# A change to a kernel

A Trainium2 kernel in raw Bass. Each change is traced through the code before it is run; then its result is given, and at the end why.

## The inputs

From the reference program:

~~~python
kernel_name = 'mk_xattn_ffn_d2_seqx_r8_6b820c'
~~~

The reference program's inputs, by name, type and shape:

~~~text
x: float32 [8, 128, 128]
ctx_1024: float32 [8, 128, 128]
mask_BxS2_bk0: bool [8, 128]
L0_xattn_ln_x_w: float32 [128]
L0_xattn_ln_x_b: float32 [128]
L0_xattn_ln_l_w: float32 [128]
L0_xattn_ln_l_b: float32 [128]
L0_xattn_Wq: float32 [128, 512]
L0_xattn_Wkv: float32 [128, 1024]
L0_xattn_q_scale: float32 [64]
L0_xattn_k_scale: float32 [64]
L0_xattn_Wo: float32 [512, 128]
L0_xattn_ln_o_w: float32 [128]
L0_xattn_ln_o_b: float32 [128]
L0_ffn_qweights: int32 [6, 128, 128]
L0_ffn_scales: float32 [6, 128, 8]
L0_ffn_biases: float32 [6, 128]
L0_ffn_lora_a: float32 [6, 32, 128]
L0_ffn_lora_b: float32 [6, 128, 32]
L0_ffn_ln_gamma: float32 [3, 128]
L0_ffn_ln_beta: float32 [3, 128]
L1_xattn_W_qa: float32 [8, 128, 128]
L1_xattn_b_qa: float32 [8, 128]
L1_xattn_W_ka: float32 [8, 128, 128]
L1_xattn_b_ka: float32 [8, 128]
L1_xattn_W_va: float32 [8, 128, 128]
L1_xattn_b_va: float32 [8, 128]
L1_xattn_W_qt: float32 [8, 128, 128]
L1_xattn_b_qt: float32 [8, 128]
L1_xattn_W_kt: float32 [8, 128, 128]
L1_xattn_b_kt: float32 [8, 128]
L1_xattn_W_vt: float32 [8, 128, 128]
L1_xattn_b_vt: float32 [8, 128]
L1_xattn_W_o: float32 [8, 128, 128]
L1_xattn_b_o: float32 [8, 128]
L1_xattn_W_ffn: float32 [8, 128, 128]
L1_xattn_b_ffn: float32 [8, 128]
L1_xattn_gamma: float32 [8, 128]
L1_xattn_beta: float32 [8, 128]
L1_xattn_gating_factor: float32 [8]
L1_ffn_w_gate: float32 [352, 128]
L1_ffn_w_up: float32 [352, 128]
L1_ffn_w_down: float32 [128, 352]
~~~

## The kernel

This version passes the check below. Parts that the changes do not touch are left out, as marked.

~~~python
import math
from contextlib import ExitStack
import numpy as np
import concourse.bass as bass
from concourse import mybir
from concourse.alu_op_type import AluOpType as ALU
F32, F32R, BF16 = mybir.dt.float32, mybir.dt.float32r, mybir.dt.bfloat16
ACT = mybir.ActivationFunctionType
AX = mybir.AxisListType
P = 128
B = 8
D = 128
H = 8
DH0 = 64
DH1 = D // H
# ... lines 16 to 40 left out
def build(nc, x, ctx, mask, wq, wkv, wo, qweights, qscales, lora_a, lora_b, vecs, ropebias, w1, gating,
          w_gate, w_up, w_down, consts, out):
    es = ExitStack()
    with es:
# ... lines 45 to 56 left out
        ident = cst[:, C_ID:C_ID + P]
# ... lines 58 to 62 left out
        x_rows = sb("x_rows", [P, B, D])
        c_rows = sb("c_rows", [P, B, D])
        wq_s = sb("wq_s", [P, H * DH0])
        wkv_s = sb("wkv_s", [P, 2 * H * DH0])
        wo_s = sb("wo_s", [P, PAIRS, D])
# ... lines 68 to 73 left out
        bc = sb("bc", [P, 10, P])
        BC_B1, BC_LNOW, BC_LNOB, BC_BVA, BC_BO, BC_BFFN = 0, 3, 4, 5, 7, 8
# ... lines 76 to 85 left out
        cn = sb("cn", [P, 2, D])
        xl = sb("xl", [P, 2, D])
# ... lines 88 to 109 left out
        y_rows = sb("y_rows", [P, B, D])
        qw_i = qkn[0][:, :, :].rearrange("p a b -> p (a b)")[:, 0:NLIN * D].bitcast(mybir.dt.int32)\
            .rearrange("p (l d) -> p l d", l=NLIN)
        qw_s = sb("qw_s", [P, NLIN, D // GROUP])
# ... lines 114 to 116 left out
        lbT = sb("lbT", [RANK, NLIN, D])
        wffn = sb("wffn", [P, NLIN, D])
        w1_s = qkn[1][:, :, :].rearrange("p a b -> p (a b)")[:, 0:8 * D].rearrange("p (m d) -> p m d", m=8)
        w1T = sb("w1T", [P, 8, D])
        w1rot = sb("w1rot", [P, 4, D])
        gate = sb("gate", [P, 1])
        NWG = 6 * D + FF
# ... lines 124 to 126 left out
        wdT = sb("wdT", [P, 3, D])
# ... lines 128 to 130 left out
        hT = big1[:, 0:1024]
# ... lines 132 to 137 left out
        rows_n = big1[:, 6144:7168].rearrange("p (b d) -> p b d", b=B)
# ... lines 139 to 160 left out
        R = [pb(f"ring{i}", 512) for i in range(2)]
        S = [pb(f"scores{c}", 1024) for c in range(2)]
        O = [pb(f"outs{i}", 512) for i in range(2)]
        banks = [R[0][:, :], R[1][:, :], S[0][:, 0:512], S[0][:, 512:1024], S[1][:, 0:512],
                 S[1][:, 512:1024], O[0][:, :], O[1][:, :]]
        ld = {n: sem(f"ld_{n}") for n in ("cst", "ctx", "x", "vec", "bc", "mask", "wkv", "wq", "wo", "ffn",
                                          "lora", "w1", "fp4")}
        stored = sem("stored")
        vchain = sem("vchain")
# ... lines 170 to 224 left out
        rows_ready = sem("rows_ready")
# ... lines 226 to 233 left out
        hrows_ps = sem("hrows_ps")
        x2_ready = sem("x2_ready")
# ... lines 236 to 240 left out
        rope_sum = sem("rope_sum")
# ... lines 242 to 267 left out
        def _(sp):
# ... lines 269 to 274 left out
            sp.dma_start(x_rows[:, :, :], x_src).then_inc(ld["x"], 16)
# ... lines 276 to 289 left out
            for t in range(B):
                sp.wait_ge(out_rdy, t + 1)
                sp.dma_start(out[t, :, :], x_rows[:, t, :]).then_inc(stored, 16)
            sp.wait_ge(stored, 16 * B)
        @block.gpsimd
        def _(pool):
# ... lines 296 to 312 left out
            def scale_qk(t, par):
                pool.wait_ge(A.xposed, count(t - 2, 2, 3))
                nc.gpsimd.tensor_tensor(
                    qkn[par][:, :, :].rearrange("p k (h d) -> p (k h) d", d=DH0),
                    raw[:, t, :, :].rearrange("p k (h d) -> p (k h) d", d=DH0),
                    rn[:, t, :].unsqueeze(2).broadcast_to([P, 3 * H, DH0]), ALU.mult).then_inc(A.input_ready, 1)
# ... lines 319 to 326 left out
            pool.wait_ge(ld["bc"], 64)
            nc.gpsimd.tensor_tensor(x_rows[:, :, :], x_rows[:, :, :],
                                    bc[:, BC_LNOB, :].unsqueeze(1).broadcast_to([P, B, P]), ALU.add)\
# ... lines 330 to 348 left out
            nc.gpsimd.memset(w4[FF - 2 * P:P, 0:6 * D].rearrange("p (k c i) -> p k c i", k=2, c=3)[:, :, 2, :], 0.0)\
# ... lines 350 to 372 left out
            def stage_q(t, par, k):
                pool.wait_ge(C.shifted, count(t - 2, 1, 2))
                kind = 2 * k + 1
                nc.gpsimd.tensor_tensor(
                    qblk[par][kind].rearrange("p (h n) -> p h n", h=H),
                    q_hl[:, kind, bass.ds(t * P, P)].unsqueeze(1).broadcast_to([P, H, P]),
                    headmask.unsqueeze(2).broadcast_to([P, H, P]), ALU.mult).then_inc(q_lower, 1)
# ... lines 380 to 393 left out
            pool.wait_ge(rows_ready, 2)
            nc.gpsimd.tensor_tensor(x3b, rows_n, bc[:, BC_BO, :].unsqueeze(1).broadcast_to([P, B, P]), ALU.add)\
# ... lines 396 to 420 left out
        def _(act):
# ... lines 422 to 426 left out
            for k, (row, n) in enumerate(((R_BIAS, 1), (R_BIAS + 2, 1), (R_BIAS + 4, 1), (R_LNOW, 6))):
                act.dma_start(bc[:, k:k + n, :], vecs[row:row + n, :].partition_broadcast(P)).then_inc(ld["bc"], 16)
# ... lines 429 to 436 left out
            def save_v(t, half):
                act.wait_ge(projected, count(t, (1, 4)[half], 5))
                nc.scalar.activation(
                    v0[:, t, half, 0:H * V0].rearrange("p (h n) -> p h n", n=V0)[:, :, 0:DH0],
                    banks[(3, 6)[half]].rearrange("p (h d) -> p h d", d=DH0), ACT.Copy).then_inc(v_saved, 1)
# ... lines 442 to 458 left out
            nc.scalar.activation(w1T[:, QA:KT, :], banks[2][:, 0:3 * D], ACT.Copy)
            nc.scalar.activation(w1T[:, KT, :], banks[2][:, 3 * D:4 * D], ACT.Copy, scale=gate[:, :])
            nc.scalar.activation(w1T[:, VA:WF + 1, :], banks[3], ACT.Copy).then_inc(prep_a, 1)
            act.wait_ge(prep_ps, 3)
            nc.scalar.activation(lbT[:, 0:4, :], banks[6][0:RANK, :], ACT.Copy)
            nc.scalar.activation(lbT[:, 4:6, :], banks[7][0:RANK, 0:2 * D], ACT.Copy).then_inc(prep_a, 1)
# ... lines 465 to 472 left out
            def hi_k(t, par, half):
                act.wait_ge(A.xposed, count(t, 1 + half, 3))
                act.wait_ge(A.shifted, count(t - 2, 1, 2))
                nc.scalar.activation(kT_hi[par][:, :, half * P:(half + 1) * P],
                                     R[1 - half][:, :].rearrange("p (k n) -> p k n", n=P), ACT.Copy,
                                     scale=kscol[:, :]).then_inc(A.hi_ready, 1)
            def hi_q(t, par):
                act.wait_ge(A.xposed, count(t, 0, 3))
                for e in range(2):
                    rows = slice(64 * e, 64 * e + 64)
                    last = nc.scalar.activation(qz_hi[par][rows, :, e, :],
                                                R[0][rows, :].rearrange("p (k n) -> p k n", n=P), ACT.Copy)
# ... lines 485 to 489 left out
            def outT(a, t, cols):
                act.wait_ge(a.oT_ps, count(t))
                act.wait_ge(a.y_ps, count(t - 1))
                nc.scalar.activation(oT[:, 0:cols // P, :], R[1][:, 0:cols], ACT.Copy).then_inc(a.oT_ready, 1)
            def save_y(t):
                act.wait_ge(A.y_ps, count(t))
                nc.scalar.activation(y_rows[:, t, :], R[1][:, 0:D], ACT.Copy).then_inc(A.y_ready, 1)
# ... lines 497 to 509 left out
            nc.scalar.activation(wffn[:, 0:4, :], banks[4], ACT.Copy)
            nc.scalar.activation(wffn[:, 4:6, :], banks[5][:, 0:2 * D], ACT.Copy).then_inc(prep_a, 1)
# ... lines 512 to 514 left out
            attend0(0, 0, False, True)
            with act.Fori(0, B // 2 - 1) as i:
                attend0(2 * i + 1, 1, True, True)
                attend0(2 * i + 2, 0, True, True)
            attend0(B - 1, 1, True, False)
            outT(A, B - 1, 512)
            save_y(B - 1)
            def hidden_transposed(g):
                for t in (2 * g, 2 * g + 1):
                    act.wait_ge(hqT_ps, t + 1)
                    if t >= 2:
                        act.wait_ge(dn_ps, t - 1)
                    nc.scalar.activation(hqT[t % 2][:, 0:2 * P], R[t % 2][:, 0:2 * P], ACT.Copy)
                    nc.scalar.activation(hqT[t % 2][0:CW[2], 2 * P:3 * P], R[t % 2][0:CW[2], 2 * P:3 * P],
                                         ACT.Copy).then_inc(hqT_rdy, 1)
            def rows_transposed(n, dst, scale=1.0, bias=0.0):
                act.wait_ge(rowsT_ps, n)
                for g in range(2):
                    last = nc.scalar.activation(dst[:, g * 512:(g + 1) * 512], R[g][:, :], ACT.Identity, bias=bias,
                                                scale=scale)
                last.then_inc(rowsT, 1)
            def upper(n):
                w, g = ROTATIONS[n]
                act.wait_ge(rope_sum, n + 1)
                src = rope_t[n // 4][2 * (n % 2)]
                if w in (KA, KT):
                    m = (KA, KT).index(w)
                    dst = k_hl[:, 4 * g:4 * g + 4, 2 * m, :]
                    nc.scalar.activation(dst.bitcast(F32R), src.rearrange("p (b n) -> p b n", n=P), ACT.Copy)
                    nc.scalar.activation(k_bf[:, m, g * 512:(g + 1) * 512], src, ACT.Copy).then_inc(rope_hi, 1)
                else:
                    nc.scalar.activation(q_hl[:, 2 * (QA, QT).index(w), g * 512:(g + 1) * 512].bitcast(F32R), src,
                                         ACT.Copy).then_inc(rope_hi, 1)
            act.wait_ge(ctxT_ps, 1)
            for g in range(2):
                last = nc.scalar.activation(ctxT[:, g * 512:(g + 1) * 512], banks[2 + g], ACT.Copy)
            last.then_inc(ctxT_rdy, 1)
            rows_transposed(1, hT)
            for blk in range(3):
                for g in range(2):
                    n = 2 * blk + g + 1
                    act.wait_ge(upT_ps, n)
                    nc.scalar.activation(gT[g], banks[4 + g], ACT.Gelu, bias=vcol[:, R_BETA + blk:R_BETA + blk + 1],
                                         scale=vcol[:, R_GAMMA + blk:R_GAMMA + blk + 1]).then_inc(gelu, 1)
                for g in range(2):
                    act.wait_ge(down_ps, 2 * blk + g + 1)
                    nc.scalar.activation(hT[:, g * 512:(g + 1) * 512], banks[6 + g], ACT.Identity,
# ... lines 562 to 567 stand in the diff
                upper(n)
            act.wait_ge(w4T_ps, 1)
            for k in range(2):
                for c, width in enumerate(CW):
                    nc.scalar.activation(wguT[:, k, c * P:c * P + width], banks[2 + k][:, c * P:c * P + width], ACT.Copy)
            for c, width in enumerate(CW):
                last = nc.scalar.activation(wdT[0:width, c, :], R[0][0:width, c * P:(c + 1) * P], ACT.Copy)
            last.then_inc(w4T_rdy, 1)
            def narrow_q(t, par, k):
                act.wait_ge(C.scored, count(t - 2, 3, 4))
                act.wait_ge(q_spread, count(t, k, 2))
                nc.scalar.activation(q_bf[par][:, k, :, :].rearrange("p h n -> p (h n)"),
                                     qblk[par][2 * k].bitcast(F32), ACT.Copy).then_inc(q_narrow, 1)
            def transposed_z(t, par):
                act.wait_ge(C.oT_ps, count(t + 1))
                act.wait_ge(zff_ps, count(t - 2))
                nc.scalar.activation(zT[par], R[1][:, P:2 * P], ACT.Identity, bias=vcol[:, R_B1:R_B1 + 1],
                                     scale=vcol[:, R_G1:R_G1 + 1]).then_inc(zT_ready, 1)
            def attend1(t, par, behind, more):
                if more >= 1:
                    narrow_q(t + 1, 1 - par, 1)
                exponentials(C, t, 0, 0.0)
                if behind >= 2:
                    transposed_z(t - 2, par)
                if behind >= 1:
                    outT(C, t - 1, P)
                exponentials(C, t, 1, 0.0)
                if more >= 2:
                    narrow_q(t + 2, par, 0)
            narrow_q(0, 0, 0)
            narrow_q(0, 0, 1)
            upper(6)
            narrow_q(1, 1, 0)
            upper(7)
            attend1(0, 0, 0, 2)
            attend1(1, 1, 1, 2)
            with act.Fori(1, B // 2 - 1) as i:
                attend1(2 * i, 0, 2, 2)
                attend1(2 * i + 1, 1, 2, 2)
            attend1(B - 2, 0, 2, 1)
            attend1(B - 1, 1, 2, 0)
            def rows_quantized(g):
                act.wait_ge(xqT_ps, g + 1)
                nc.scalar.activation(xqT[g], R[g][:, :], ACT.Copy).then_inc(xqT_rdy, 1)
            def silus(t):
                act.wait_ge(gu_ps, t + 1)
                nc.scalar.activation(sil[t % 2], banks[2 + 2 * (t % 2)][:, 0:FF], ACT.Silu).then_inc(silu, 1)
            rows_quantized(0)
            transposed_z(B - 2, 0)
# ... lines 617 to 634 left out
        def _(dve):
# ... lines 636 to 642 left out
            nc.vector.tensor_copy(ident_bf[:, :], ident)
# ... lines 644 to 646 left out
            nc.vector.tensor_scalar(mask_f[:, :], mask_u8[:, :], MASKED, -MASKED, ALU.mult, ALU.add)
            dve.wait_ge(zeroed, 1)
            nc.vector.tensor_scalar(maskrow[0:1, :, 0:P], maskr_u8[:, :].rearrange("o (b t) -> o b t", b=B),
                                    MASKED, -MASKED, ALU.mult, ALU.add)
# ... lines 651 to 669 left out
            nc.vector.tensor_scalar(vpe[:, 0:B], mv[:, 0:B, 1], EPS, None, ALU.add).then_inc(statd, 1)
            dve.wait_ge(prep_a, 1)
            link(nc.vector.tensor_scalar(gate[:, :], gate[:, :], 1.0, None, ALU.add))
            nc.vector.reciprocal(gate[:, :], gate[:, :]).then_inc(prep_v, 1)
            dve.wait_ge(ld["x"], 16)
            for t in range(B, 2 * B):
                last = nc.vector.bn_stats(stat[:, t, :], x_rows[:, t - B, :])
# ... lines 677 to 680 left out
            nc.vector.tensor_scalar(vpe[:, B:2 * B], mv[:, B:2 * B, 1], 1.0 + EPS, EPS * EPS, ALU.mult, ALU.add)\
                .then_inc(statd, 1)
            dve.wait_ge(ld["ffn"], 32)
            link(nc.vector.tensor_scalar(w_deq, qw_i, 1.0 / 7.5, -1.0, ALU.mult, ALU.add))
            nc.vector.tensor_tensor(w_deq.rearrange("p l (g c) -> p (l g) c", c=GROUP),
                                    w_deq.rearrange("p l (g c) -> p (l g) c", c=GROUP),
                                    qw_s[:, :, :].rearrange("p l g -> p (l g)").unsqueeze(2)
                                    .broadcast_to([P, NLIN * D // GROUP, GROUP]), ALU.mult).then_inc(prep_v, 1)
# ... lines 689 to 696 left out
            def normalize(t, par):
# ... lines 698 to 700 left out
                nc.vector.tensor_scalar(xl[:, par, :], x_rows[:, t, :], mv[:, t + B, 0:1], rstd[:, bass.ds(t + B, 1)],
                                        ALU.subtract, ALU.mult).then_inc(ln_ready, 1)
            def save_qk(t, k):
                dve.wait_ge(squared, count(t, k, 3))
                nc.vector.tensor_copy(raw[:, t, k, :], banks[(2, 4, 5)[k]]).then_inc(copied, 1)
                nc.vector.tensor_reduce(ssq[:, t, k * H:(k + 1) * H],
                                        sq[:, k * 512:(k + 1) * 512].rearrange("p (h d) -> p h d", d=DH0),
                                        axis=AX.X, op=ALU.add).then_inc(summed, 1)
# ... lines 709 to 743 left out
            def max_operand(a, t, par):
                dve.wait_ge(a.maxT, count(t))
                dve.wait_ge(a.shifted, count(t - 2, 1, 2))
                nc.vector.tensor_tensor(mblk[par][0:H, :, :],
                                        R[1][0:H, 0:P].unsqueeze(1).broadcast_to([H, 4, P]),
                                        cst[0:H, C_M4:C_M4 + 4].unsqueeze(2).broadcast_to([H, 4, P]),
                                        ALU.mult).then_inc(a.mblk_ready, 1)
            def divide(a, t, g, dh):
# ... lines 752 to 756 left out
                nc.vector.tensor_tensor(
                    o_rows[:, 4 * g * dh:4 * (g + 1) * dh].rearrange("p (h d) -> p h d", d=dh), heads[:, :, 0:dh],
                    rden[:, 4 * g:4 * g + 4].unsqueeze(2).broadcast_to([P, 4, dh]), ALU.mult).then_inc(a.divided, 1)
            def moments(src, at, tiles, eps_scale=1.0):
                for t in range(tiles):
                    last = nc.vector.bn_stats(stat[:, at + t, :], src[:, t, :])
                link(last)
                for t in range(tiles):
                    last = nc.vector.bn_aggr(mv[:, at + t, :], stat[:, at + t, :])
                link(last)
                nc.vector.tensor_scalar(vpe[:, at:at + tiles], mv[:, at:at + tiles, 1], EPS, None, ALU.add)\
                    .then_inc(statd, 1)
            def normalized(n, dst, src, at, tiles):
                dve.wait_ge(powed, n)
                for t in range(tiles):
                    last = nc.vector.tensor_scalar(dst[:, t, :], src[:, t, :], mv[:, at + t, 0:1],
                                                   rstd[:, at + t:at + t + 1], ALU.subtract, ALU.mult)
                return last
            def along(v, tiles=B):
                return v.unsqueeze(1).broadcast_to([P, tiles, P])
            def quantize_levels(src, n, between=None):
# ... lines 778 to 780 left out
                spread = lambda v: v[:, 0:blocks].unsqueeze(2).broadcast_to([P, blocks, GROUP])
# ... lines 782 to 791 left out
                link(nc.vector.tensor_tensor(sum_, ratio, step, ALU.add))
# ... lines 793 to 796 left out
            def levels_scaled(dst, levels, n):
                as_blocks = lambda v: v.rearrange("p (b c) -> p b c", c=GROUP)
                return nc.vector.tensor_tensor(
                    as_blocks(dst), as_blocks(levels),
                    sc4[:, 0:n // GROUP].unsqueeze(2).broadcast_to([P, n // GROUP, GROUP]), ALU.mult)
# ... lines 802 to 807 left out
            def y_variance(t, par):
                dve.wait_ge(y_moments, count(t, 1, 3))
                nc.vector.tensor_scalar(vpe[:, bass.ds(t, 1)], mv[:, par, 1:2], EPS, None, ALU.add).then_inc(y_moments, 1)
            def residual(t, par):
                nc.vector.scalar_tensor_tensor(out=y_rows[:, t, :], in0=y_rows[:, t, :], scalar=mv[:, par, 0:1],
                                               in1=bc[:, BC_LNOW, :], op0=ALU.subtract, op1=ALU.mult)\
# ... lines 814 to 816 left out
                nc.vector.scalar_tensor_tensor(out=x_rows[:, t, :], in0=y_rows[:, t, :],
                                               scalar=rstd[:, bass.ds(t, 1)], in1=x_rows[:, t, :], op0=ALU.mult,
                                               op1=ALU.add).then_inc(x_moments, 1)
            def x_sums(t, par):
                nc.vector.bn_stats(stat[:, 2 + par, :], x_rows[:, t, :]).then_inc(x_moments, 1)
            def x_mean(t, par):
                nc.vector.bn_aggr(mv[:, 2 + par, :], stat[:, 2 + par, :]).then_inc(x_moments, 1)
            def x_variance(t, par):
                dve.wait_ge(x_moments, count(t, 3, 5))
                nc.vector.tensor_scalar(vpe[:, bass.ds(t + B, 1)], mv[:, 2 + par, 1:2], EPS, None, ALU.add)\
                    .then_inc(x_moments, 1)
            def x_rows_normed(t, par):
                dve.wait_ge(x_powed, count(t))
                nc.vector.tensor_scalar(y_rows[:, t, :], x_rows[:, t, :], mv[:, 2 + par, 0:1], rstd[:, bass.ds(t + B, 1)],
# ... lines 831 to 869 left out
            dve.wait_ge(ld["bc"], 64)
# ... lines 871 to 905 left out
            for k in range(4):
                dve.wait_ge(v1_ps, k + 1)
                last = nc.vector.tensor_tensor(
                    v1[:, 2 * k:2 * k + 2, :, 0:H * V1].rearrange("p b c (h n) -> p (b c) h n", n=V1)[:, :, :, 0:DH1],
                    banks[4 + k].rearrange("p (c h d) -> p c h d", c=4, d=DH1),
                    bc[:, BC_BVA:BC_BVA + 2, :].rearrange("p c (h d) -> p c h d", d=DH1).unsqueeze(1)
                    .broadcast_to([P, 2, 2, H, DH1]), ALU.add)
                last.then_inc(v1_rdy, 1)
            as4 = lambda v: v.rearrange("p (b n) -> p b n", n=P)
            def rotation(n):
                w, g = ROTATIONS[n]
                cos, sin = (2, 3) if w in (KA, KT) else (0, 1)
                t0, t1 = rope_t[n // 4][2 * (n % 2)], rope_t[n // 4][2 * (n % 2) + 1]
                straight, turned = rope_banks(n)
                dve.wait_ge(rope_ps, n + 1)
                if n >= 2:
                    dve.wait_ge(rope_rdy, n - 1)
                nc.vector.scalar_tensor_tensor(out=as4(t0), in0=as4(banks[straight]),
                                               scalar=vcol[:, R_BQA + w:R_BQA + w + 1],
                                               in1=along(rope[:, cos, :], 4), op0=ALU.add, op1=ALU.mult)
                link(nc.vector.scalar_tensor_tensor(out=as4(t1), in0=as4(banks[turned]), scalar=rbcol[:, w:w + 1],
                                                    in1=along(rope[:, sin, :], 4), op0=ALU.add, op1=ALU.mult))
                nc.vector.tensor_tensor(t0, t0, t1, ALU.add).then_inc(rope_sum, 1)
            def rotation_parts(n):
                w, g = ROTATIONS[n]
                m = (KA, KT, QA, QT).index(w)
                t0 = rope_t[n // 4][2 * (n % 2)]
                dve.wait_ge(rope_hi, n + 1)
                if m < 2:
                    hi, lo = k_hl[:, 4 * g:4 * g + 4, 2 * m, :], k_hl[:, 4 * g:4 * g + 4, 2 * m + 1, :]
                    nc.vector.tensor_tensor(lo.bitcast(F32R), as4(t0), hi, ALU.subtract).then_inc(rope_rdy, 1)
                else:
                    hi = q_hl[:, 2 * (m - 2), g * 512:(g + 1) * 512]
                    lo = q_hl[:, 2 * (m - 2) + 1, g * 512:(g + 1) * 512]
                    nc.vector.tensor_tensor(lo.bitcast(F32R), t0, hi, ALU.subtract).then_inc(rope_rdy, 1)
            for blk in range(3):
                for g in range(2):
                    n = 2 * blk + g + 1
                    dve.wait_ge(up_ps, n)
                    moments(banks[2 + g].rearrange("p (t d) -> p t d", d=D), 4 * g, 4)
                for g in range(2):
                    n = 2 * blk + g + 1
                    rows = banks[2 + g].rearrange("p (t d) -> p t d", d=D)
                    if n > 2:
                        dve.wait_ge(upT_ps, n - 2)
                    normalized(2 + n, yn[g].rearrange("p (t d) -> p t d", d=D), rows, 4 * g, 4).then_inc(up_norm, 1)
                if blk:
                    rotation_parts(blk - 1)
# ... lines 954 to 967 stand in the diff
            rotation(4)
            rotation(5)
            rotation_parts(4)
            rotation_parts(5)
            def spread_q(t, par, k):
                dve.wait_ge(C.shifted, count(t - 2, k, 2))
                nc.vector.tensor_tensor(
                    qblk[par][2 * k].rearrange("p (h n) -> p h n", h=H),
                    q_hl[:, 2 * k, bass.ds(t * P, P)].unsqueeze(1).broadcast_to([P, H, P]),
                    headmask.unsqueeze(2).broadcast_to([P, H, P]), ALU.mult).then_inc(q_spread, 1)
            def save_z(t):
                dve.wait_ge(C.y_ps, count(t))
                nc.vector.tensor_tensor(z_rows[:, t, :], R[1][:, 0:D], x3b[:, t, :], ALU.add).then_inc(C.y_ready, 1)
            def z_sums(t, par):
                nc.vector.bn_stats(stat[:, par, :], z_rows[:, t, :]).then_inc(z_moments, 1)
            def z_mean(t, par):
                nc.vector.bn_aggr(mv[:, par, :], stat[:, par, :]).then_inc(z_moments, 1)
            def z_variance(t, par):
                dve.wait_ge(z_moments, count(t, 1, 3))
                nc.vector.tensor_scalar(vpe[:, bass.ds(t, 1)], mv[:, par, 1:2], EPS, None, ALU.add).then_inc(z_moments, 1)
            def z_normalized(t, par):
                dve.wait_ge(z_powed, count(t))
                dve.wait_ge(C.oT_ps, count(t - 1))
                nc.vector.tensor_scalar(zn[par], z_rows[:, t, :], mv[:, par, 0:1], rstd[:, bass.ds(t, 1)],
                                        ALU.subtract, ALU.mult).then_inc(z_normed, 1)
            def x4_biased(t):
                dve.wait_ge(zff_ps, count(t))
                nc.vector.tensor_tensor(z_rows[:, t, :], R[1][:, D:2 * D], bc[:, BC_BFFN, :], ALU.add)\
                    .then_inc(x4_moments, 1)
            def x4_added(t):
                dve.wait_ge(x4_moments, count(t, 0, 5))
                nc.vector.scalar_tensor_tensor(out=x_rows[:, t, :], in0=z_rows[:, t, :], scalar=0.0,
                                               in1=x_rows[:, t, :], op0=ALU.max, op1=ALU.add).then_inc(x4_moments, 1)
            def x4_sums(t, par):
                nc.vector.bn_stats(stat[:, 2 + par, :], x_rows[:, t, :]).then_inc(x4_moments, 1)
            def x4_mean(t, par):
                nc.vector.bn_aggr(mv[:, 2 + par, :], stat[:, 2 + par, :]).then_inc(x4_moments, 1)
            def x4_variance(t, par):
                dve.wait_ge(x4_moments, count(t, 3, 5))
                nc.vector.tensor_copy(means[:, bass.ds(t, 1)], mv[:, 2 + par, 0:1])
                nc.vector.tensor_scalar(vpe[:, bass.ds(t + B, 1)], mv[:, 2 + par, 1:2], EPS, None, ALU.add)\
                    .then_inc(x4_moments, 1)
            def attend1_vecs(t, par, behind, more):
                if more >= 2:
                    spread_q(t + 2, par, 0)
                maximum(C, t + 1, 1 - par, 0)
                if behind >= 1:
                    save_z(t - 1)
                if behind >= 2:
                    x4_biased(t - 2)
                if behind >= 1:
                    dve.wait_ge(C.y_ready, count(t - 1))
                maximum(C, t + 1, 1 - par, 1)
                if behind >= 1:
                    z_sums(t - 1, 1 - par)
                if behind >= 2:
                    x4_added(t - 2)
                    dve.wait_ge(x4_moments, count(t - 2, 1, 5))
                if behind >= 1:
                    dve.wait_ge(z_moments, count(t - 1, 0, 3))
                maximum(C, t + 1, 1 - par, 2)
                if behind >= 1:
                    z_mean(t - 1, 1 - par)
                if behind >= 2:
                    x4_sums(t - 2, par)
                    dve.wait_ge(x4_moments, count(t - 2, 2, 5))
                maximum(C, t + 1, 1 - par, 3)
                if behind >= 1:
                    z_variance(t - 1, 1 - par)
                if behind >= 2:
                    x4_mean(t - 2, par)
                divide(C, t, 0, DH1)
                max_operand(C, t + 1, 1 - par)
                if behind >= 2:
                    x4_variance(t - 2, par)
                if more >= 2:
                    spread_q(t + 2, par, 1)
                divide(C, t, 1, DH1)
                if behind >= 1:
                    z_normalized(t - 1, 1 - par)
            dve.wait_ge(rope_rdy, 6)
            spread_q(0, 0, 0)
            spread_q(0, 0, 1)
            rotation(6)
            rotation_parts(6)
            maximum(C, 0, 0, 0)
            maximum(C, 0, 0, 1)
            maximum(C, 0, 0, 2)
            maximum(C, 0, 0, 3)
            max_operand(C, 0, 0)
            spread_q(1, 1, 0)
            spread_q(1, 1, 1)
            rotation(7)
# ... lines 1061 to 1066 stand in the diff
                attend1_vecs(2 * i + 1, 1, 2, 2)
            def x4_normalized(g):
                for t in range(4 * g, 4 * g + 4):
                    dve.wait_ge(x4_powed, count(t))
                    last = nc.vector.tensor_scalar(rows_n[:, t, :], x_rows[:, t, :], means[:, t:t + 1],
                                                   rstd[:, B + t:B + t + 1], ALU.subtract, ALU.mult)
                link(last)
            x4_normalized(0)
            attend1_vecs(B - 2, 0, 2, 1)
            def quantize_rows(g, between=None):
                at = slice(g * 512, (g + 1) * 512)
                levels = quantize_levels(rows_n.rearrange("p b d -> p (b d)")[:, at], 512, between)
                dve.wait_ge(vchain, done[0])
                levels_scaled(xq[:, at], levels, 512).then_inc(xq_rdy, 1)
            def z_rest(t, par):
                dve.wait_ge(C.y_ready, count(t))
                z_sums(t, par)
                dve.wait_ge(z_moments, count(t, 0, 3))
                z_mean(t, par)
                z_variance(t, par)
            def x4_rest(t, par):
                x4_biased(t)
                x4_added(t)
                dve.wait_ge(x4_moments, count(t, 1, 5))
                x4_sums(t, par)
                dve.wait_ge(x4_moments, count(t, 2, 5))
                x4_mean(t, par)
                x4_variance(t, par)
            def gated(t):
                dve.wait_ge(silu, t + 1)
                at = (t % 2) * FF
                nc.vector.tensor_tensor(hidden[(t // 2) % 2][:, at:at + FF], sil[t % 2],
                                        banks[3 + 2 * (t % 2)][:, 0:FF], ALU.mult).then_inc(hid, 1)
            def quantize_hidden(g, between=None):
                dve.wait_ge(hid, 2 * g + 2)
                if g >= 2:
                    dve.wait_ge(hqT_ps, 2 * g - 2)
                levels = quantize_levels(hidden[g % 2], 2 * FF, between)
                dve.wait_ge(vchain, done[0])
                levels_scaled(hq[g % 2], levels, 2 * FF).then_inc(hq_rdy, 1)
            def add_ffn(g):
                for t in (2 * g, 2 * g + 1):
                    dve.wait_ge(dn_ps, t + 1)
                    nc.vector.tensor_tensor(x_rows[:, t, :], banks[6 + t % 2][:, 0:D], x_rows[:, t, :], ALU.add)\
                        .then_inc(out_rdy, 1)
            def rows_of_next_to_last():
                save_z(B - 2)
# ... lines 1114 to 1138 left out
        def _(pe):
            mm = nc.tensor.matmul
            pe.wait_ge(vchain, 1)
            pe.wait_ge(ld["vec"], 32)
            nc.tensor.transpose(R[0][:, 0:NVEC], vec_rows[:, :], ident[0:NVEC, 0:NVEC])
            nc.tensor.transpose(R[0][:, 32:36], rb_rot[:, :], ident[0:4, 0:4])
            nc.tensor.transpose(R[0][:, 40:40 + B], mask_f[:, :], ident[0:B, 0:B]).then_inc(prep_ps, 1)
            pe.wait_ge(ld["w1"], 32)
            for m in range(8):
                last = nc.tensor.transpose(banks[2 + m // 4][:, (m % 4) * P:(m % 4 + 1) * P], w1_s[:, m, :], ident)
            last.then_inc(prep_ps, 1)
            pe.wait_ge(ld["lora"], 48)
            for l in range(NLIN):
                last = nc.tensor.transpose(banks[6 + l // 4][0:RANK, (l % 4) * P:(l % 4 + 1) * P], lb_rows[:, l, :],
                                           ident)
            last.then_inc(prep_ps, 1)
            def transposes(t, par):
                pe.wait_ge(ln_ready, count(t))
                pe.wait_ge(lnT_ready, count(t - 2, 1, 2))
                nc.tensor.transpose(R[par][:, 0:P], cn[:, par, :], ident)
                nc.tensor.transpose(R[par][:, P:2 * P], xl[:, par, :], ident).then_inc(xposed, 1)
            def project(t, par, more):
# ... lines 1161 to 1163 left out
                mm(banks[2], cT[par][:, :], wkv_s[:, 0:512], start=True, stop=True).then_inc(projected, 1)
                pe.wait_ge(v_saved, count(t - 1, 0, 2))
                mm(banks[3], cT[par][:, :], wkv_s[:, 512:1024], start=True, stop=True).then_inc(projected, 1)
# ... lines 1167 to 1171 left out
                mm(banks[4], lT[par][:, :], wq_s[:, :], start=True, stop=True).then_inc(projected, 1)
                pe.wait_ge(copied, count(t - 1, 2, 3))
                pe.wait_ge(squared, count(t - 1, 2, 3))
                mm(banks[5], lT[par][:, :], wkv_s[:, 0:512], start=True, stop=True).then_inc(projected, 1)
                pe.wait_ge(v_saved, count(t - 1, 1, 2))
                mm(banks[6], lT[par][:, :], wkv_s[:, 512:1024], start=True, stop=True).then_inc(projected, 1)
# ... lines 1178 to 1190 left out
            for l in range(NLIN):
                dst = banks[4 + l // 4][:, (l % 4) * P:(l % 4 + 1) * P]
                mm(dst, w_deq[:, l, :], ident, start=True, stop=False)
                last = mm(dst, la_s[l // 4][:, l % 4, :], lbT[:, l, :], start=False, stop=True)
            last.then_inc(prep_ps, 1)
            def qk_transposes(t, par, which):
# ... lines 1197 to 1204 left out
                for pair in range(PAIRS):
                    last = nc.tensor.transpose(R[which % 2][:, pair * P:(pair + 1) * P],
                                               qkn[par][:, (1, 0, 2)[which], pair * P:(pair + 1) * P], ident)
# ... lines 1208 to 1213 left out
            def scores_for_max(t, par, pair):
# ... lines 1215 to 1218 left out
                mm(R[bank][:, :], row0hot[:, :], maskrow[:, t, :].unsqueeze(1).broadcast_to([P, 2, 2 * P]),
                   start=True, stop=False)
                for e in range(2):
                    last = mm(R[bank][:, e * 256:(e + 1) * 256], qz_hi[par][:, pair, e, :], kT_hi[par][:, pair, :],
                              start=False, stop=(e == 1))
                last.then_inc(A.scored, 1)
            def max_transpose(a, t, par):
                pe.wait_ge(a.maxed, count(t, 3, 4))
                mm(R[1][0:H, 0:P], negmax[par][:, :], ident_bf[:, :], start=True, stop=True).then_inc(a.maxT, 1)
            def shifted_scores0(t, par, half, g):
# ... lines 1229 to 1232 left out
                mm(bank, grouphot[:, g, :], mblk[par][:, :, :], start=True, stop=False)
                for pair in (2 * g, 2 * g + 1):
                    dst = S[half][:, pair * 256:(pair + 1) * 256]
                    keys = slice(half * P, (half + 1) * P)
                    mm(dst, kT_hi[par][:, pair, keys], qz_hi[par][:, pair, :, :], start=False, stop=False)
                    mm(dst, kT_hi[par][:, pair, keys], qz_lo[par][:, pair, :, :], start=False, stop=False)
                    last = mm(dst, kT_lo[par][:, pair, keys], qz_hi[par][:, pair, :, :], start=False,
# ... lines 1240 to 1242 left out
            def mix(a, t, pair, v, width):
# ... lines 1244 to 1247 left out
                for h in (2 * pair, 2 * pair + 1):
                    for half in range(2):
                        last = mm(O[pair // 2][:, (h % 4) * VN:(h % 4 + 1) * VN], probs[half][:, h, :],
                                  v[:, t, half, h * width:h * width + VN], start=(half == 0), stop=(half == 1))
                last.then_inc(a.mixed, 1)
            def out_transposes(a, t, tiles):
                pe.wait_ge(a.divided, count(t, 1, 2))
                for k in range(tiles):
                    last = nc.tensor.transpose(R[1][:, k * P:(k + 1) * P], o_rows[:, k * P:(k + 1) * P], ident)
                last.then_inc(a.oT_ps, 1)
            def project_out0(t):
                pe.wait_ge(A.oT_ready, count(t))
                for pair in range(PAIRS):
                    last = mm(R[1][:, 0:D], oT[:, pair, :], wo_s[:, pair, :], start=(pair == 0),
# ... lines 1262 to 1269 left out
                    qk_transposes(t + 1, 1 - par, 1)
                shifted_scores0(t, par, 1, 0)
                if more:
                    qk_transposes(t + 1, 1 - par, 2)
                shifted_scores0(t, par, 1, 1)
                if before:
                    if more:
                        pe.wait_ge(A.lo_ready, count(t + 1, 1, 3))
                    out_transposes(A, t - 1, PAIRS)
                if more:
                    scores_for_max(t + 1, 1 - par, 0)
                if before:
                    project_out0(t - 1)
                if more:
                    scores_for_max(t + 1, 1 - par, 1)
                mix(A, t, 0, v0, V0)
                if more:
                    scores_for_max(t + 1, 1 - par, 2)
                mix(A, t, 1, v0, V0)
                if more:
                    scores_for_max(t + 1, 1 - par, 3)
                mix(A, t, 2, v0, V0)
                if more:
                    max_transpose(A, t + 1, 1 - par)
                mix(A, t, 3, v0, V0)
            for which in range(3):
                qk_transposes(0, 0, which)
            for pair in range(4):
                scores_for_max(0, 0, pair)
            max_transpose(A, 0, 0)
            attend0_mms(0, 0, False, True)
            pe.wait_ge(ld["wo"], 16)
            with pe.Fori(0, B // 2 - 1) as i:
                attend0_mms(2 * i + 1, 1, True, True)
                attend0_mms(2 * i + 2, 0, True, True)
            attend0_mms(B - 1, 1, True, False)
            pe.wait_ge(A.y_ready, count(B - 2))
            out_transposes(A, B - 1, PAIRS)
            project_out0(B - 1)
            pe.wait_ge(A.expd, count(B - 1, 1, 2))
            for t in range(B):
                last = nc.tensor.transpose(banks[2 + t // 4][:, (t % 4) * P:(t % 4 + 1) * P], c_rows[:, t, :], ident)
            last.then_inc(ctxT_ps, 1)
            pe.wait_ge(ctxT_rdy, 1)
            pe.wait_ge(A.divided, count(B - 1, 1, 2))
            for t in range(B):
                last = mm(banks[4 + t // 2][:, (t % 2) * 256:(t % 2 + 1) * 256], ctxT[:, t * P:(t + 1) * P],
# ... lines 1317 to 1322 stand in the diff
                last = nc.tensor.transpose(R[t // 4][:, (t % 4) * P:(t % 4 + 1) * P], y_rows[:, t, :], ident)
            last.then_inc(rowsT_ps, 1)
            pe.wait_ge(rowsT, 1)
            def rotation_products(n):
                w, g = ROTATIONS[n]
                src = (ctxT if w in (KA, KT) else x3T)[:, g * 512:(g + 1) * 512]
                if n in (1, 2):
                    pe.wait_ge(rope_sum, n)
                elif n >= 5:
                    pe.wait_ge(rope_sum, n - 1)
# ... lines 1333 to 1344 stand in the diff
                    if n > 2:
                        pe.wait_ge(h_ready, n - 2)
                    for t in range(4):
                        last = mm(banks[2 + g][:, t * P:(t + 1) * P], hT[:, (4 * g + t) * P:(4 * g + t + 1) * P],
                                  wffn[:, 2 * blk, :], start=False, stop=t == 3)
                    last.then_inc(up_ps, 1)
                rotation_products(blk)
                for g in range(2):
                    if blk == 0:
                        pe.wait_ge(v1_rdy, g + 3)
                    mm(banks[6 + g], ident, hT[:, g * 512:(g + 1) * 512], start=True, stop=False)
                for g in range(2):
                    n = 2 * blk + g + 1
                    pe.wait_ge(up_norm, n)
                    if n > 2:
                        pe.wait_ge(gelu, n - 2)
                    else:
                        pe.wait_ge(v1_rdy, n)
                    for t in range(4):
                        last = nc.tensor.transpose(banks[4 + g][:, t * P:(t + 1) * P], yn[g][:, t * P:(t + 1) * P],
                                                   ident)
# ... lines 1366 to 1382 stand in the diff
                    last = nc.tensor.transpose(R[g][:, (t % 4) * P:(t % 4 + 1) * P], rows_n[:, t, :], ident)
                last.then_inc(rowsT_ps, 1)
            for g in range(2):
                pe.wait_ge(rowsT, 2 + g)
# ... lines 1387 to 1392 stand in the diff
                                        w4q[0:width, (3 * k + c) * D:(3 * k + c + 1) * D], ident[0:width, 0:width])
            for c, width in enumerate(CW):
                last = nc.tensor.transpose(R[0][0:width, c * P:(c + 1) * P],
                                           w4q[:, 768 + c * P:768 + c * P + width], ident)
            last.then_inc(w4T_ps, 1)
            def scores_for_max1(t, par, pair):
                bank = PAIR_BANK[pair]
                if pair == 0:
                    pe.wait_ge(q_narrow, count(t, 1, 2))
                bank_free(C, t, pair)
                for e in range(2):
                    for k in range(2):
                        last = mm(R[bank][:, e * 256 + k * P:e * 256 + (k + 1) * P],
                                  q_bf[par][:, k, 2 * pair + e, :], k_bf[:, k, bass.ds(t * P, P)], start=True,
                                  stop=True)
                last.then_inc(C.scored, 1)
            def shifted_scores1(t, par, half):
                pe.wait_ge(C.mblk_ready, count(t))
                pe.wait_ge(k_staged, count(t))
                pe.wait_ge(q_lower, count(t, 1, 2))
                pe.wait_ge(C.expd, count(t - 1, half, 2))
                for g in range(2):
                    bank = S[half][:, g * 512:(g + 1) * 512]
                    cols = slice(g * 512, (g + 1) * 512)
                    k_hi, k_lo = k_st[par][:, 2 * half, :], k_st[par][:, 2 * half + 1, :]
                    q_hi, q_lo = qblk[par][2 * half][:, cols], qblk[par][2 * half + 1][:, cols]
                    mm(bank, grouphot[:, g, :], mblk[par][:, :, :], start=True, stop=False)
                    mm(bank, k_hi, q_hi, start=False, stop=False)
                    mm(bank, k_hi, q_lo, start=False, stop=False)
                    last = mm(bank, k_lo, q_hi, start=False, stop=True)
                last.then_inc(C.shifted, 1)
            def z_and_out_transposes(t, par):
                pe.wait_ge(z_normed, count(t))
                pe.wait_ge(C.mblk_ready, count(t + 2))
                nc.tensor.transpose(R[1][:, P:2 * P], zn[par], ident)
                out_transposes(C, t + 1, 1)
            def last_linear(t, par):
                pe.wait_ge(zT_ready, count(t))
                mm(R[1][:, D:2 * D], zT[par], w1T[:, WF, :], start=True, stop=True).then_inc(zff_ps, 1)
            def project_out1(t):
                pe.wait_ge(C.oT_ready, count(t))
                mm(R[1][:, 0:D], oT[:, 0, :], w1T[:, WO, :], start=True, stop=True).then_inc(C.y_ps, 1)
            def attend1_mms(t, par, behind, more):
                shifted_scores1(t, par, 0)
                if behind >= 2:
                    z_and_out_transposes(t - 2, par)
# ... lines 1439 to 1474 left out
            def gate_up(t):
                if t >= 2:
                    pe.wait_ge(hid, t - 1)
                for k in range(2):
                    last = mm(banks[2 + 2 * (t % 2) + k][:, 0:FF], xqT[t // 4][:, (t % 4) * P:(t % 4 + 1) * P],
                              wguT[:, k, :], start=True, stop=True)
                last.then_inc(gu_ps, 1)
            def down(g):
                pe.wait_ge(hq_rdy, g + 1)
                for t in (2 * g, 2 * g + 1):
# ... lines 1485 to 1487 left out
                    for c, width in enumerate(CW):
                        last = nc.tensor.transpose(R[t % 2][0:width, c * P:(c + 1) * P],
                                                   hq[g % 2][:, at + c * P:at + c * P + width], ident)
                    last.then_inc(hqT_ps, 1)
                for t in (2 * g, 2 * g + 1):
# ... lines 1493 to 1495 left out
                    for c, width in enumerate(CW):
                        last = mm(banks[6 + t % 2][:, 0:D], hqT[t % 2][0:width, c * P:(c + 1) * P],
                                  wdT[0:width, c, :], start=(c == 0), stop=(c == 2))
                    last.then_inc(dn_ps, 1)
            def quantized_to_T(g):
                pe.wait_ge(xq_rdy, g + 1)
                for t in range(4):
                    last = nc.tensor.transpose(R[g][:, t * P:(t + 1) * P], xq[:, (4 * g + t) * P:(4 * g + t + 1) * P],
                                               ident)
# ... lines 1505 to 1509 left out
            nc.tensor.transpose(R[1][:, P:2 * P], zn[0], ident)
# ... lines 1511 to 1519 left out
            nc.tensor.transpose(R[1][:, P:2 * P], zn[1], ident).then_inc(zT_ps, 1)
# ... lines 1521 to 1550 left out
def kernel(**i):
# ... lines 1552 to 1578 left out
    out = nc.dram_tensor("out_rows", (B, P, D), F32, kind="ExternalOutput").ap()
# ... lines 1580 to 1582 left out
~~~

## The check

Each version is built for the chip and then run in the instruction-level simulator with its race detector on. The run must end, and the outputs must be finite and agree with the reference within bounds. A version can fail by a data race, a semaphore race, a deadlock, NaN or inf, wrong values, a read of memory that it has not written, or a refusal by the build. The simulator fills memory that was never written with NaN and refuses most reads of bytes that still belong to an earlier tile.

## Change 1, to the kernel above

~~~diff
--- before.py
+++ after.py
@@ -562,6 +562,10 @@
                                          bias=vcol[:, R_BIAS + 2 * blk + 1:R_BIAS + 2 * blk + 2]).then_inc(h_ready, 1)
                 upper(blk)
             for g in range(2):
+                act.wait_ge(hrows_ps, g + 1)
+                nc.scalar.activation(x_rows[:, 4 * g:4 * g + 4, :].rearrange("p t d -> p (t d)"), banks[2 + g],
+                                     ACT.Copy).then_inc(x2_ready, 1)
+            for g in range(2):
                 act.wait_ge(rowsT_ps, 2 + g)
                 nc.scalar.activation(x3T[:, g * 512:(g + 1) * 512], R[g][:, :], ACT.Copy).then_inc(rowsT, 1)
             for n in range(3, 6):
@@ -954,14 +958,11 @@
                 rotation(blk)
             for g in range(2):
                 dve.wait_ge(hrows_ps, g + 1)
-                part = x_rows[:, 4 * g:4 * g + 4, :]
-                nc.vector.tensor_tensor(part, R[g][:, :].rearrange("p (t d) -> p t d", d=D), part, ALU.add)\
-                    .then_inc(x2_ready, 1)
-                dve.wait_ge(x2_ready, g + 1)
-                moments(part, 4 * g, 4)
+                moments(banks[2 + g].rearrange("p (t d) -> p t d", d=D), 4 * g, 4)
             rotation_parts(2)
             for g in range(2):
-                normalized(9 + g, rows_n[:, 4 * g:4 * g + 4, :], x_rows[:, 4 * g:4 * g + 4, :], 4 * g, 4)\
+                normalized(9 + g, rows_n[:, 4 * g:4 * g + 4, :],
+                           banks[2 + g].rearrange("p (t d) -> p t d", d=D), 4 * g, 4)\
                     .then_inc(rows_ready, 1)
             rotation(3)
             rotation_parts(3)
@@ -1061,6 +1062,7 @@
             rotation_parts(7)
             attend1_vecs(0, 0, 0, 2)
             dve.wait_ge(x3b_ready, 1)
+            dve.wait_ge(x2_ready, 2)
             attend1_vecs(1, 1, 1, 2)
             with dve.Fori(1, B // 2 - 1) as i:
                 attend1_vecs(2 * i, 0, 2, 2)
@@ -1317,6 +1319,11 @@
                           w1T[:, VA:VT + 1, :], start=True, stop=True)
                 if t % 2:
                     last.then_inc(v1_ps, 1)
+            def up_bias(blk, g):
+                mm(banks[2 + g].rearrange("p (t d) -> p t d", d=D), ident,
+                   bc[:, BC_B1 + blk, :].unsqueeze(1).broadcast_to([P, 4, P]), start=True, stop=False)
+            up_bias(0, 0)
+            up_bias(0, 1)
             pe.wait_ge(A.y_ready, count(B - 1))
             for t in range(B):
                 pe.wait_ge(x_normed, count(t))
@@ -1333,12 +1340,7 @@
                 straight, turned = rope_banks(n)
                 mm(banks[straight], w1T[:, w, :], src, start=True, stop=True)
                 mm(banks[turned], w1rot[:, w, :], src, start=True, stop=True).then_inc(rope_ps, 1)
-            def up_bias(blk, g):
-                mm(banks[2 + g].rearrange("p (t d) -> p t d", d=D), ident,
-                   bc[:, BC_B1 + blk, :].unsqueeze(1).broadcast_to([P, 4, P]), start=True, stop=False)
             pe.wait_ge(prep_v, 4)
-            up_bias(0, 0)
-            up_bias(0, 1)
             for blk in range(3):
                 for g in range(2):
                     n = 2 * blk + g + 1
@@ -1366,17 +1368,21 @@
                     last.then_inc(upT_ps, 1)
                     if blk < 2:
                         up_bias(blk + 1, g)
+                    else:
+                        mm(banks[2 + g], ident, x_rows[:, 4 * g:4 * g + 4, :].rearrange("p t d -> p (t d)"),
+                           start=True, stop=False)
                 for g in range(2):
                     n = 2 * blk + g + 1
                     pe.wait_ge(gelu, n)
                     mm(banks[6 + g], wffn[:, 2 * blk + 1, :], gT[g], start=False, stop=True).then_inc(down_ps, 1)
-            pe.wait_ge(rope_sum, 3)
             for g in range(2):
                 pe.wait_ge(h_ready, 5 + g)
                 for t in range(4 * g, 4 * g + 4):
-                    last = nc.tensor.transpose(R[g][:, (t % 4) * P:(t % 4 + 1) * P], hT[:, t * P:(t + 1) * P], ident)
+                    last = mm(banks[2 + g][:, (t % 4) * P:(t % 4 + 1) * P], hT[:, t * P:(t + 1) * P], ident,
+                              start=False, stop=t % 4 == 3)
                 last.then_inc(hrows_ps, 1)
             rotation_products(3)
+            pe.wait_ge(rope_sum, 3)
             for g in range(2):
                 pe.wait_ge(rows_ready, g + 1)
                 for t in range(4 * g, 4 * g + 4):
@@ -1387,6 +1393,7 @@
                 rotation_products(4 + 2 * g)
                 rotation_products(5 + 2 * g)
             pe.wait_ge(w4q_rdy, 1)
+            pe.wait_ge(x2_ready, 2)
             for k in range(2):
                 for c, width in enumerate(CW):
                     nc.tensor.transpose(banks[2 + k][:, c * P:c * P + width],
~~~

### Trace

1. The diff, hunk by hunk.
 - ACT: two new copies of `banks[2 + g]` (S[0] halves) into `x_rows`, each after `hrows_ps`, each incrementing `x2_ready`.
 - DVE: the residual add from `R[g]` is gone. `moments` and `normalized(9 + g)` now read `banks[2 + g]`.
 - DVE: new wait `x2_ready >= 2` before `attend1_vecs(1, ...)`.
 - PE: `up_bias(0, 0)` and `up_bias(0, 1)` move up, before the waits on `A.y_ready` and `prep_v`.
 - PE: their old place is removed.
 - PE: at blk 2, `x_rows` goes through `ident` into `banks[2 + g]`. The `hT` transposes into `R[g]` become accumulating matmuls into `banks[2 + g]`, and the wait `rope_sum >= 3` moves below `rotation_products(3)`.
 - PE: new wait `x2_ready >= 2` before the w4 transposes into banks 2 and 3.

2. Early `up_bias`. Are banks 2 and 3 free? They are S[0]. PE waited for `A.expd` at B-1, then wrote the ctx transposes there, then waited `ctxT_rdy >= 1`, which ACT increments after reading both banks in order. The v1 products between use banks 4 to 7. The banks are free.

3. Is `bc[:, BC_B1 + blk, :]` loaded by then? It comes by DMA counted in `ld["bc"]`, four DMAs, 64. DVE waits `ld["bc"] >= 64`, and `residual` reads `bc` inside stage A. PE has waited for `A.divided` of tile B-1, but the placement of the stage A calls relative to line 870 is left out. Pool also waits 64 before adding to `x_rows`. What `prep_v` 4 stands for is also left out. No printed line rewrites bias rows 0 to 2, so nothing printed breaks this move.

4. The new x matmul. At blk 2, g = 0, PE has waited `up_norm >= 5`, so DVE's `normalized` read of bank 2 is complete. For g = 1 it is 6 and bank 3. `start=True` then overwrites the bank with x, 512 fp32 columns, one bank. Operands `ident` and `x_rows` are SBUF fp32, the output is PSUM: legal.

5. Who wrote `x_rows` before that? DVE's update increments `x_moments`. The statistics follow, and `x_rows_normed` waits `x_powed`. PE waits `pe.wait_ge(x_normed, count(t))` for every t before the y transposes, so it starts after the updates.

6. The hT matmul. `mm(dst, hT[:, t*P...], ident, start=False)` gives hT transposed times identity, which is [tokens, D], the same value the transpose gave. Columns (t % 4) * 128 of bank 2+g were all written by the `start=True` matmul, so their bits are set and this adds. No second `start=True` reaches these banks before the readers. PE waits `h_ready >= 5 + g`, incremented by ACT for the blk 2 halves: 6 increments in all, 5 and 6 being the right ones. Values are x + h.

7. Does the moved `rope_sum` wait leave a hole? Products 1 and 2 wait for `rope_sum` 1 and 2, product 3 has no wait of its own, and product 5 waits 4. The body of `rope_banks` is left out, so which banks product 3 takes cannot be read. The row transposes into `R[g]` still follow the wait for 3. The old hrows writes into R no longer exist. Nothing printed turns this into a fault.

8. ACT writes over `x_rows`. PE's read of the same rows comes before the hT matmuls whose last one increments `hrows_ps`. The Trainium skill's TensorE page says matmuls complete in program order, so the read is over. DVE's former reads of `x_rows` ended before `x_normed`. The next printed read is `x4_added(0)` in `attend1_vecs(2, ...)`, after DVE's `x2_ready >= 2`. That closes.

9. Deadlock? ACT passes `upper(2)` once DVE has run `rotation(2)`, whose products PE issued in blk 2. PE's hT products need only `h_ready` 5 and 6, incremented before `upper(2)`. DVE needs `hrows_ps` 1 and 2 and then `powed` as before; the count of `moments` calls is unchanged, so 9 and 10 remain right. PE's `x2_ready >= 2` is met by two ACT copies that wait only on `hrows_ps`. No cycle appears.

10. Semaphore `x2_ready`: formerly DVE alone, now ACT alone, 0 to 2. Waits for 2 on DVE and PE take the full count. Good.

11. Reuse of banks 2 and 3 by the w4 transposes. ACT's reads are covered by `x2_ready >= 2`. DVE's `normalized` reads are covered by `rows_ready` 1 and 2, waited before the row transposes.

12. What happens between the two readers of one bank? Bank 2, g = 0: PE increments `hrows_ps` to 1. ACT has `act.wait_ge(hrows_ps, g + 1)` and then reads all of `banks[2]`, 128 partitions, 512 columns. DVE has `dve.wait_ge(hrows_ps, g + 1)` and then runs four `bn_stats` on the same bank. Both are released by the same increment. Does another wait keep them apart? ACT's previous item is `upper(2)`, which needs `rope_sum >= 3` from DVE's `rotation(2)`, just before DVE's wait. So both engines can be at the bank together. DVE does not wait for `x2_ready` until `attend1_vecs(1, ...)`, and ACT has no wait on `statd`, `powed` or `rows_ready` before its copies.

13. The same holds for g = 1 on bank 3 with `hrows_ps` 2. A slower ACT copy could also meet `normalized`, which reads bank 2+g after `powed`.

14. Is that harmless because both only read? The Trainium skill's PSUM page says no: two different engines on one bank and 32-partition quadrant at once raise `PSUM_COLLISION`, ScalarE read with VectorE read included, and the reads mostly return wrong data. All four quadrants are shared here. Elsewhere the kernel orders such a pair: `save_qk` has `dve.wait_ge(squared, ...)` ahead of its PSUM copy. In the old code only DVE read `R[g]` here, so this pair is new.

15. Precision and legality of the rest: `ACT.Copy` from PSUM fp32 to SBUF fp32 is legal. `normalized` has one PSUM tensor input, which satisfies the one-PSUM-input rule.

16. Weighing. Values, counts and buffer reuse close in the printed lines. The fault left is the unordered pair of ACT and DVE reads on banks 2 and 3, made likely to overlap by a common releasing increment. The remaining doubt is whether the check's detector reports a conflict between two reads; if it does not, the version should pass. Next behind are the unseen `rope_banks(3)` and `prep_v` contents. The forecast is a PSUM bank conflict.

Verdict before the run: it fails with a data race (chance of passing: 38 in 100).

### Result

The version failed with a data race.

~~~text
PsumBankConflict: PSUM bank conflict (core 0): Activation READ(scores0) and the earlier DVE READ(scores0) both use PSUM bank 2, partitions 0-31, and nothing orders them: the earlier instruction is DVE instruction #399 and engine Activation is only synchronized with DVE instructions through #395.
Prior Instruction I-2004 : DVE BNStats out=[dt.float32@stat_set+18:[[96, 128], [1, 6]]] in=[dt.float32@scores0_set+384:[[1024, 128], [1, 128]]]  update:S[vchain]++1
Current Instruction I-852 : ACT Activation wait:S[hrows_ps]>=1 out=[dt.float32@x_rows_set:[[1024, 128], [1, 512]]] in=[dt.float32@scores0_set:[[1024, 128], [1, 512]], 0, 1, 0] func=ActivationFunctionType.Copy  update:S[x2_ready]++1
~~~

## Trying a fix

Steps 12 to 14 found this: Activation I-852 is the new `x_rows` copy, waiting only `hrows_ps` 1; DVE I-2004, instruction #399, is a `bn_stats` on bank 2, while Activation knows DVE through #395. The copy must follow `normalized` too; `rows_ready` `g + 1` marks that, per bank.

~~~diff
--- before.py
+++ after.py
@@ -564,4 +564,5 @@
             for g in range(2):
                 act.wait_ge(hrows_ps, g + 1)
+                act.wait_ge(rows_ready, g + 1)
                 nc.scalar.activation(x_rows[:, 4 * g:4 * g + 4, :].rearrange("p t d -> p (t d)"), banks[2 + g],
                                      ACT.Copy).then_inc(x2_ready, 1)
~~~

`rows_ready` `g + 1` follows DVE's statistics and `normalized` on bank 2 + g, so both reader pairs become ordered. `rotation_parts(2)` needs only `upper(2)`, which precedes the wait, so the printed lines form no cycle; the left-out `powed` producer is likely Pool. No count changes, and later DVE and PE users still wait for `x2_ready` 2. The main remaining risk is a fault hidden behind the first, such as in the left-out `rope_banks`. Chance of passing: 88 in 100.

The patched version passed the check.

The run confirms that waiting for `rows_ready` orders the two readers in the simulator; the patched version was not run on a chip. The patch cures the fault and keeps every part of the change. It gives up an overlap: the first `x3T` copy, behind both `x_rows` copies, now also waits for `rows_ready` 2. That Pool produces `powed` was a guess at left-out lines, marked as likely. The try's statement that the copy must follow `normalized` is too strict: by the printed lines, a DVE wait for `x2_ready` `g + 1` before `moments` would order the same readers the other way round, with the copy first. That variant was not run.

## Why change 1 failed

The deciding rule is in the message and in the Trainium skill's PSUM page: two engines may not use one bank and quadrant at once, even if both read. Before the change only DVE read the result, in `R[g]`, so no wait between two readers was needed.

The fault is real on a chip: the PSUM page measured ScalarE-read with VectorE-read raising `PSUM_COLLISION`, mostly with wrong data read. This kernel on a chip: not run.

The trace in hindsight. The forecast before the run was right. Step 12 decided it, and step 14 supplied the rule for two reads. Step 16's doubt whether the detector reports two reads is settled by the message. The patched version keeps the early `up_bias`, the accumulation of x and h, and the moved `rope_sum` wait, so the doubts of steps 3 and 7 close for the simulator. Those two rested on left-out lines (`rope_banks`, the placement of the stage A calls, `prep_v`), and step 5 relied on `x_normed`, whose increment is not printed. Step 13's second overlap, with `normalized`, is not named by the message, but the repair's wait covers it as well.

To carry over. When a result moves to a PSUM bank that a second engine now also reads, look for a wait between the two readers themselves; a shared wait on the producer leaves them free to collide. Either reader may go first, but where one wait alone orders them it must cover the first reader's last access: with DVE first, as in the patch, that is `normalized` and not just the statistics.
